# Low-mode Hartley convolution with learned filters, mode mixing and blur

A Trainium2 kernel in raw Bass, and a series of changes to it. Each change is traced through the code, then its result is given.

The kernel issues one instruction stream per engine and orders them only by counted semaphores. For each of 8 samples TensorE transforms the input in two stages with VectorE transposes between them, ScalarE turns a logit into filter gains `kb`, and TensorE and VectorE form coefficients, products, edge terms and mode sums by way of PSUM banks 6 and 7. GpSimd blurs the sums over the samples into `acc`, while VectorE adds the last sample's share. After that loop TensorE mixes the modes with `w_sb`, and `turn`, `to_columns` and `to_rows` build the blurred output. ScalarE and VectorE share the PSUM copies into `modes`, `cols` and `rows`, and the SP queue stores `rows`.

## The inputs

The reference program's inputs, by name, type and shape:

~~~text
x: float32 [8, 32, 128, 128]
L0_conv_conv_w: float32 [72, 32]
L0_conv_bn_gamma: float32 [72]
L0_conv_bn_beta: float32 [72]
L0_conv_bn_mean: float32 [72]
L0_conv_bn_var: float32 [72]
L0_conv_lamb_l: float32 [32]
L0_conv_lamb_h: float32 [32]
L0_conv_inside_all: float32 [32, 1, 1]
L1_conv_w1: float32 [32, 32, 20, 20]
~~~

## The kernel

This version passes the check below.

~~~python
from contextlib import ExitStack
import numpy as np
import concourse.bass as bass
from concourse import mybir
N, C, H = 8, 32, 128
MODES = 20
GROUPS, TAPS = 8, 9
J, Q, S = 4, 3, 2
SQ = S * Q
PLANE = SQ * MODES
HALFP = Q * MODES
HALF = 33
NW = 2 * HALF
NF = MODES + 1
TRIPLES = 12
BPAD = 32
REACH = 4
LOWER = 12
SLOTS = 12
EDGE = SLOTS - 1
LANES = MODES + 1
MAIN = EDGE * LANES
NTAB = MAIN + 9
FILTERS = GROUPS * TAPS
KROWS = FILTERS + 2
FREQ = ([2, 1, 0, 19, 18, 3, 4, 5, 15, 16, 17], [6, 7, 8, 12, 13, 14, 9, 10, 11, None, None])
FORWARD = ((2, -1), (5, 1), (0, 1), (6, 1))
MIRROR = ((2, 1), (10, -1), (5, -1), (8, -1))
DC_SLOT = 2
O_LT = 0
O_RU = O_LT + 2 * 64
O_BT = O_RU + 4 * 64
O_L = O_BT + N * N
O_EYE = O_L + 6 * 64
O_EX = O_EYE + 4 * C
O_TW = O_EX + J * PLANE
O_LH = O_TW + NW
O_TURN = O_LH + 3 * H
NC128 = O_TURN + S * Q * C
P_TAB = 0
P_OWN = 4 * NTAB
P_LH = P_OWN + 3 * C
P_BN = P_LH + 3 * C
NPAR = P_BN + 4
def frequency(s, j, q):
    a = min(Q * j + q, MODES // 2)
    return a if s == 0 else (MODES - a) % MODES
def column(s, b):
    return b if s == 0 else (MODES - b) % MODES
def channel_order():
    return np.array([2 * (g * 8 + t * 4 + i) + e for t in range(2) for g in range(2)
                     for e in range(2) for i in range(4)])
def gaussian():
    k = np.exp(-0.5 * np.arange(-REACH, REACH + 1, dtype=np.float32) ** 2)
    return (k / k.sum()).astype(np.float64)
def blur_matrix(n):
    k = gaussian()
    m = np.zeros((n, n))
    for o in range(n):
        for i in range(2 * REACH + 1):
            m[o, min(max(o + i - REACH, 0), n - 1)] += k[i]
    return m
def constants():
    th = 2 * np.pi / H
    h = np.arange(H)
    edge = np.zeros((2, H))
    edge[0, 1], edge[0, H - 1] = 1, -1
    edge[1, H - 2], edge[1, 0] = 1, -1
    taps = [(di, dj) for di in (-1, 0, 1) for dj in (-1, 0, 1)]
    lt = np.zeros((H, 2, 32))
    for half in range(2):
        for k, a in enumerate(FREQ[half]):
            if a is not None:
                lt[:, 0, half * SLOTS + k] = np.cos(th * a * h)
                lt[:, 1, half * SLOTS + k] = np.sin(th * a * h)
        lt[:, 0, half * SLOTS + EDGE] = edge[half]
    lt = np.tile(lt.reshape(H // 2, 2 * 64), (2, 1))
    ru = np.zeros((2, H, 2, 32))
    for lane in range(LANES):
        c, sn = np.cos(th * (lane % MODES) * h), np.sin(th * (lane % MODES) * h)
        ru[0, :, 0, lane], ru[1, :, 0, lane] = c, -sn
        ru[0, :, 1, lane], ru[1, :, 1, lane] = -sn, -c
    for e in range(2):
        ru[0, :, 0, LANES + e] = edge[e]
        ru[1, :, 1, LANES + e] = edge[e]
    ru = ru.reshape(2, 4, 32, 64).transpose(0, 2, 1, 3).reshape(64, 4 * 64)
    ru = np.tile(ru, (2, 1))
    ls = np.zeros((2, 2, 32, 6, 2, 32 * 2))
    for half in range(2):
        for ri in range(2):
            unit = 1 if ri == 0 else 1j
            for dj in (-1, 0, 1):
                for b in range(MODES):
                    eb = np.exp(1j * th * b)
                    terms = [(b, unit * eb ** dj)]
                    if ri == 0 and dj:
                        terms.append((LANES, 1) if dj < 0 else (LANES + 1, eb))
                    for lane, z in terms:
                        w = z * np.conj(eb)
                        f = (np.real(z), w.imag, -w.real) if half == 0 else (w.imag, np.real(z), -np.imag(z))
                        for k in range(3):
                            ls[half, ri, lane, dj + 1, 0, k * MODES + b] = f[k]
            unit = 1 if ri == 0 else -1j
            for di in (-1, 0, 1):
                for e in range(2):
                    for k0, a in enumerate(FREQ[half]):
                        if a is None:
                            continue
                        ea = np.exp(1j * th * a)
                        z = unit * ea ** di
                        w = z * np.conj(ea)
                        f = (np.real(z), w.imag, -w.real) if e == 0 else (w.imag, np.real(z), -np.imag(z))
                        for k in range(3):
                            ls[half, ri, e * EDGE + k0, 3 + di + 1, 1, k * MODES + a] = f[k]
    lsum = np.stack([ls[..., i, 0 if i < 3 else 1, :] for i in range(6)], -2).reshape(128, 6 * 64)
    eye = np.zeros((2, 2, C, 2, 2, C))
    for half in range(2):
        for sign in range(2):
            eye[half, :, :, half, sign, :] = np.eye(C) * (1 - 2 * sign)
    eye = eye.reshape(128, 4 * C)
    phi = lambda a: np.array([1, np.cos(th * a), np.sin(th * a)])
    ex = np.zeros((128, J, 2, Q, MODES))
    for j in range(J):
        half, (at, step) = j // 2, FORWARD[j]
        for q in range(Q):
            a0 = FREQ[half][at + step * q]
            for b0 in range(MODES):
                for (a, b), sign in (((a0, b0), (1, 1)), (((MODES - a0) % MODES, (MODES - b0) % MODES), (-1, 1))):
                    for k in range(3):
                        for pl in range(2):
                            ex[k * MODES + b, j, pl, q, b0] += sign[pl] * phi(a)[k]
                            ex[64 + k * MODES + a, j, pl, q, b0] += sign[pl] * phi(b)[k]
    ex = ex.reshape(128, J * PLANE)
    tab = np.zeros((KROWS, 2, 2, NTAB))
    for half in range(2):
        for k0, a in enumerate(FREQ[half]):
            if a is None:
                continue
            for lane in range(LANES):
                b = lane % MODES
                ea, eb = np.exp(1j * th * a), np.exp(1j * th * b)
                g = 1 - 1j * np.conj(ea) * np.conj(eb)
                at = k0 * LANES + lane
                for t, (di, dj) in enumerate(taps):
                    z = g * ea ** di * eb ** dj
                    tab[t:FILTERS:TAPS, half, 0, at] = z.real
                    tab[t:FILTERS:TAPS, half, 1, at] = -z.imag
                tab[FILTERS, half, 0, at], tab[FILTERS, half, 1, at] = g.real, -g.imag
                if a == 0 and b == 0:
                    tab[FILTERS + 1, half, 0, at] = 1
        for t, (di, dj) in enumerate(taps):
            if di == (-1, 1)[half]:
                tab[t:FILTERS:TAPS, half, :, MAIN + dj + 1] = 1
            if dj:
                tab[t:FILTERS:TAPS, half, :, MAIN + 3 + (0 if dj < 0 else 3) + di + 1] = 1
    kept = np.concatenate([np.arange(HALF), np.arange(H - HALF, H)])
    tw = np.zeros((2, 2, BPAD, H))
    for b in range(MODES):
        tw[0, 0, b], tw[0, 1, b] = np.cos(th * h * b), -np.sin(th * h * (b + 1))
        tw[1, 0, b], tw[1, 1, b] = -np.sin(th * h * b), -np.cos(th * h * (b + 1))
    rows = blur_matrix(H)
    tw = (tw.reshape(128, H) @ rows.T)[:, kept] * (0.5 / (H * H))
    tw[:, HALF] = 0
    lh = np.zeros((3, 128, H))
    for s in range(3):
        for a in range(MODES + 1):
            lh[s, s * NF + a] = rows @ np.cos(th * h * a)
            lh[s, 64 + s * NF + a] = rows @ np.sin(th * h * a)
    wide = np.zeros((128, NC128), np.float32)
    order = np.arange(C).reshape(C // 2, 2).T.reshape(-1)
    wide[:, O_LT:O_RU] = lt
    wide[:, O_RU:O_BT] = ru
    wide[:, O_BT:O_L] = blur_matrix(N).T.reshape(1, -1)
    wide[:, O_L:O_EYE] = lsum
    wide[:, O_EYE:O_EX] = eye
    wide[:, O_EX:O_TW] = ex
    wide[:, O_TW:O_LH] = tw
    wide[:, O_LH:O_TURN] = lh.reshape(3, 128, H // 2, 2).transpose(1, 0, 3, 2).reshape(128, -1)
    for s in range(S):
        for q in range(Q):
            at = O_TURN + (s * Q + (q if s == 0 else Q - 1 - q)) * C
            wide[q * C:(q + 1) * C, at:at + C] = blur_matrix(C).T[:, order]
    narrow = np.zeros((KROWS, P_LH), np.float32)
    narrow[:, P_TAB:P_OWN] = tab.reshape(KROWS, -1)
    group = channel_order() // (C // GROUPS)
    narrow[:FILTERS, P_OWN:P_OWN + C] = (np.arange(FILTERS) // TAPS)[:, None] == group[None]
    narrow[FILTERS, P_OWN + C:P_OWN + 2 * C] = 1
    narrow[FILTERS + 1, P_OWN + 2 * C:P_LH] = -1
    return wide, narrow
def hartley_conv_kernel(nc, x, wide, narrow, conv_wt, mix_w, out):
    fp32 = mybir.dt.float32
    ALU = mybir.AluOpType
    ACT = mybir.ActivationFunctionType
    HC = C // 2
    RING = 3
    def view(ap, *dims):
        return bass.AP(tensor=ap.tensor, offset=ap.offset, ap=[ap.ap[0], *[list(d) for d in dims]])
    def from_(n, least):
        return not isinstance(n, int) or n >= least
    ctx = ExitStack()
    with ctx:
        def sb(name, shape):
            return ctx.enter_context(nc.sbuf_tensor(name, shape, fp32))
        def sem(name):
            return ctx.enter_context(nc.semaphore(name))
        x_ring = sb("x_ring", [128, RING, HC, 2, H])
        k_wide = sb("k_wide", [128, NC128])
        k_tab = sb("k_tab", [KROWS, NPAR])
        conv_sb = sb("conv_sb", [C, FILTERS])
        w_sb = sb("w_sb", [128, S * Q * MODES, C])
        y_sb = sb("y_sb", [128, 2, 8, 4, 32])
        spec = sb("spec", [128, 2, SLOTS, 32])
        prod = sb("prod", [128, 2, EDGE, LANES])
        edges = sb("edges", [128, 6, 32])
        edges_t = sb("edges_t", [128, 6, C])
        basis = sb("basis", [128, C])
        bn = sb("bn", [KROWS, 6])
        gain = sb("gain", [KROWS, 3, C])
        gmask = sb("gmask", [KROWS, C])
        lf = sb("lf", [96, 1])
        kb = sb("kb", [KROWS, C])
        parts = sb("parts", [128, 2, 2, HALFP])
        spread = sb("spread", [128, N, PLANE])
        acc = sb("acc", [128, N, PLANE])
        idle = sb("idle", [128, 256])
        mixin = sb("mixin", [128, HALFP, J, 3, N])
        mixed = sb("mixed", [Q * C, N, S * J, BPAD])
        modes = sb("modes", [128, 2, (C + 2) * NF + 1])
        cols = sb("cols", [128, 2, TRIPLES, NW])
        rows = sb("rows", [128, 2, C // 2, 2, H])
        ps = ctx.enter_context(nc.psum_tensor("ps", [128, 8, 512], fp32))
        tables_in, turn_in, filter_in, sums_in, rest_in = map(
            sem, ("tables_in", "turn_in", "filter_in", "sums_in", "rest_in"))
        weights_in = [sem(f"weights_in{i}") for i in range(2)]
        x_in = [sem(f"x_in{i}") for i in range(2 * RING)]
        idle_ready, cleared = sem("idle_ready"), sem("cleared")
        s1_done, y_out, s2_done, spec_out = map(sem, ("s1_done", "y_out", "s2_done", "spec_out"))
        setup, root_done, logit_done, lf_done, kb_done, coef_done = map(
            sem, ("setup", "root_done", "logit_done", "lf_done", "kb_done", "coef_done"))
        edge_done, edges_out, prod_done, basis_done, basis_out, sums_done, parts_done = map(
            sem, ("edge_done", "edges_out", "prod_done", "basis_done", "basis_out", "sums_done", "parts_done"))
        spread_done, acc_done, last_share = map(sem, ("spread_done", "acc_done", "last_share"))
        zeroed, mixin_dve, mixin_act, mix_done, mixed_act, mixed_dve = map(
            sem, ("zeroed", "mixin_dve", "mixin_act", "mix_done", "mixed_act", "mixed_dve"))
        gaps_zero, turned, modes_act, modes_dve, t_done, cols_act, cols_dve = map(
            sem, ("gaps_zero", "turned", "modes_act", "modes_dve", "t_done", "cols_act", "cols_dve"))
        f_done, rows_act, rows_dve = map(sem, ("f_done", "rows_act", "rows_dve"))
        out_done = [sem(f"out_done{i}") for i in range(2)]
        B_Z, B_COEF, B_SMALL = 4, 6, 7
        AT_LOGIT, AT_BASIS, AT_SUM = 0, 16, 64
        B_T, B_F = 3, (5, 6, 7)
        B_TURN, B_MIX = 1, 5
        def const(offset, *dims):
            return view(k_wide[:, offset:offset + 1], *dims)
        block = ctx.enter_context(nc.Block())
        CHUNKS = [(s, r, 6 if s == 0 else 5) for s in range(3) for r in range(2)]
        PLACED = (1, 1, 2, 2, 3, 3)
        ROUND = 3
        @block.sync
        def _(sp):
            by_pair = x.rearrange("n (i e) (k r) w -> n (e k) i (r w)", e=2, r=2)
            def load(n, g):
                u = n % RING
                if n >= RING:
                    sp.wait_ge(s1_done, 2 * (n - RING) + g + 1)
                sp.dma_start(x_ring[:, u, 8 * g:8 * g + 8, :, :].rearrange("p i r w -> p i (r w)"),
                             by_pair[n, :, 8 * g:8 * g + 8, :]).then_inc(x_in[2 * u + g], 16)
            load(0, 0)
            sp.dma_start(k_wide[:, O_RU:O_BT], wide[:, O_RU:O_BT]).then_inc(turn_in, 16)
            load(0, 1)
            load(1, 0)
            sp.dma_start(k_tab[:, :], narrow).then_inc(filter_in, 16)
            sp.dma_start(conv_sb[:, :], conv_wt).then_inc(filter_in, 16)
            load(1, 1)
            sp.dma_start(k_wide[:, O_BT:O_TW], wide[:, O_BT:O_TW]).then_inc(sums_in, 16)
            load(2, 0)
            load(2, 1)
            part = S * Q * MODES // 2
            for n in range(3, N):
                for g in range(2):
                    load(n, g)
                if n < 5:
                    cut = slice((n - 3) * part, (n - 2) * part)
                    sp.dma_start(w_sb[:, cut, :], mix_w[:, cut, :]).then_inc(weights_in[n - 3], 16)
                if n == 5:
                    sp.dma_start(k_wide[:, O_TW:], wide[:, O_TW:]).then_inc(rest_in, 16)
            to_pair = out.rearrange("n (k g) h w -> n k (g h w)", g=2).rearrange("n k (q e) -> n q k e", e=2 * H)
            def store(n, u):
                for s in range(3):
                    sp.wait_ge(rows_act, n * ROUND + PLACED[2 * s])
                    sp.wait_ge(rows_dve, n * ROUND + PLACED[2 * s])
                    pairs = to_pair[bass.ds(n, 1), :, s:HC:3, :].rearrange("a q k e -> q (a k) e")
                    sp.dma_start(pairs, rows[:, u, s:HC:3, :, :].rearrange("q k r w -> q k (r w)")
                                 ).then_inc(out_done[u], 16)
            for n in range(2):
                store(n, n)
            with sp.Fori(1, N // 2) as it:
                for u in range(2):
                    store(it * 2 + u, u)
            for u in range(2):
                sp.wait_ge(out_done[u], 48 * (N // 2))
        @block.tensor
        def _(pe):
            def keep_busy(count):
                for _ in range(count):
                    nc.tensor.matmul(ps[:, 0, 0:256], idle[:, 0:128], idle[:, :], start=True, stop=True)
            def stage1(n, g):
                u = n % RING
                pe.wait_ge(x_in[2 * u + g], 16 * (n // RING + 1))
                if n > 0:
                    pe.wait_ge(y_out, 2 * (n - 1) + g + 1)
                for r in range(2):
                    for e in range(2):
                        rows_in = slice(64 * e, 64 * e + 64)
                        for t in range(2):
                            last = nc.tensor.matmul(ps[64 * t:64 * t + 64, 2 * g + e, :],
                                                    k_wide[rows_in, O_LT + 64 * r:O_LT + 64 * r + 64],
                                                    x_ring[rows_in, u, 8 * g + 4 * t:8 * g + 4 * t + 4, r, :],
                                                    start=(r == 0), stop=(r == 1))
                last.then_inc(s1_done, 1)
            def stage2(n, g):
                if n == 0 and g == 0:
                    pe.wait_ge(turn_in, 16)
                pe.wait_ge(y_out, 2 * n + g + 1)
                if n > 0 and g == 0:
                    pe.wait_ge(spec_out, n)
                for block_w in range(4):
                    for t in range(2):
                        rows_in = slice(64 * t, 64 * t + 64)
                        for half in range(2):
                            last = nc.tensor.matmul(
                                view(ps[64 * half:64 * half + 64, B_Z + t, 8 * g:8 * g + 1], (1, 8), (16, SLOTS)),
                                k_wide[rows_in, O_RU + 64 * block_w:O_RU + 64 * block_w + 64],
                                y_sb[rows_in, g, :, block_w, half * SLOTS:(half + 1) * SLOTS],
                                start=(block_w == 0), stop=(block_w == 3))
                last.then_inc(s2_done, 1)
            def logits(n):
                if n == 0:
                    pe.wait_ge(filter_in, 32)
                pe.wait_ge(spec_out, n + 1)
                if n > 0:
                    pe.wait_ge(parts_done, n)
                nc.tensor.matmul(ps[0:FILTERS, B_SMALL, AT_LOGIT:AT_LOGIT + 1], conv_sb[:, :],
                                 spec[0:C, n % 2, DC_SLOT, 0:1], start=True, stop=True).then_inc(logit_done, 1)
            def coefficients(n):
                pe.wait_ge(kb_done, n + 1)
                if n > 0:
                    pe.wait_ge(prod_done, n)
                for quad in range(4):
                    last = nc.tensor.matmul(ps[32 * quad:32 * quad + 32, B_COEF, 0:NTAB], kb[:, :],
                                            k_tab[:, P_TAB + quad * NTAB:P_TAB + (quad + 1) * NTAB],
                                            start=True, stop=True)
                last.then_inc(coef_done, 1)
            def edge_sums(n):
                if n == 0:
                    pe.wait_ge(sums_in, 16)
                pe.wait_ge(edges_out, n + 1)
                for k in range(3):
                    for side in range(2):
                        i = 3 * side + k
                        last = nc.tensor.matmul(ps[64 * side:64 * side + 64, B_SMALL, AT_BASIS:AT_BASIS + C],
                                                const(O_L + 64 * i, (1, 64)), edges_t[:, i, :],
                                                start=(k == 0), stop=(k == 2))
                last.then_inc(basis_done, 1)
            def mode_sums(n):
                pe.wait_ge(prod_done, n + 1)
                pe.wait_ge(basis_out, n + 1)
                u = n % 2
                def out_at(j, lo, hi):
                    return ps[32 * j:32 * j + 32, B_SMALL, AT_SUM + lo:AT_SUM + hi]
                def plus_minus(half, sign):
                    return const(O_EYE + (half * 2 + sign) * C, (1, C))
                for j in range(J):
                    at, step = FORWARD[j]
                    nc.tensor.matmul(out_at(j, 0, PLANE), plus_minus(j // 2, 0),
                                     view(prod[:, u, at, 0:1], (0, 2), (step * LANES, Q), (1, MODES)),
                                     start=True, stop=False)
                for pl in range(2):
                    for j in range(J):
                        at, step = MIRROR[j]
                        nc.tensor.matmul(out_at(j, pl * HALFP, (pl + 1) * HALFP), plus_minus(j // 2, 1 - pl),
                                         view(prod[:, u, at, MODES:MODES + 1], (step * LANES, Q), (-1, MODES)),
                                         start=False, stop=False)
                for j in range(J):
                    last = nc.tensor.matmul(out_at(j, 0, PLANE), basis[:, :], const(O_EX + j * PLANE, (1, PLANE)),
                                            start=False, stop=True)
                last.then_inc(sums_done, 1)
            pe.wait_ge(idle_ready, 1)
            keep_busy(6)
            pe.wait_ge(tables_in, 16)
            for n in range(N):
                stage1(n, 0)
                if n > 1:
                    edge_sums(n - 2)
                if n > 0:
                    stage2(n - 1, 1)
                if n > 1:
                    mode_sums(n - 2)
                stage1(n, 1)
                if n > 0:
                    logits(n - 1)
                stage2(n, 0)
                if n > 0:
                    coefficients(n - 1)
            stage2(N - 1, 1)
            edge_sums(N - 2)
            mode_sums(N - 2)
            logits(N - 1)
            keep_busy(2)
            coefficients(N - 1)
            keep_busy(3)
            edge_sums(N - 1)
            mode_sums(N - 1)
            pe.wait_ge(rest_in, 16)
            keep_busy(8)
            for half in weights_in:
                pe.wait_ge(half, 16)
            pe.wait_ge(mixin_dve, 1)
            pe.wait_ge(mixin_act, 1)
            for b in range(MODES):
                for q in range(Q):
                    at = (b % 8) * 2 * J * N
                    for s in range(S):
                        last = nc.tensor.matmul(
                            view(ps[q * C:(q + 1) * C, B_MIX + b // 8, at:at + 1], (1, 2 * J * N)),
                            w_sb[:, (s * Q + q) * MODES + b, :],
                            mixin[:, q * MODES + b, :, 1 - s:3 - s, :], start=(s == 0), stop=(s == 1))
                if b % 8 == 7 or b == MODES - 1:
                    last.then_inc(mix_done, 1)
            def turn(n):
                if from_(n, 1):
                    pe.wait_ge(modes_act, n)
                    pe.wait_ge(modes_dve, n)
                for s in range(S):
                    for j in range(J):
                        here = [q for q in range(Q) if (Q * j + q <= MODES // 2 if s == 0
                                                        else 0 < Q * j + q < MODES // 2)]
                        a = Q * j + here[0] if s == 0 else MODES - (Q * j + here[-1])
                        first = here[0] if s == 0 else Q - 1 - here[-1]
                        size = len(here) * C
                        for quad in range(4):
                            to = a + quad % 2
                            bank, slot = (0, to) if to < LOWER else (1, to - LOWER)
                            last = nc.tensor.matmul(
                                ps[32 * quad:32 * quad + 32, B_TURN + bank, slot * C:slot * C + size],
                                mixed[:, n, s * J + j, :],
                                k_wide[0:Q * C, O_TURN + (s * Q + first) * C:O_TURN + (s * Q + first) * C + size],
                                start=True, stop=True)
                last.then_inc(turned, 1)
            def await_modes(n):
                pe.wait_ge(modes_act, n + 1)
                pe.wait_ge(modes_dve, n + 1)
                if from_(n, 1):
                    pe.wait_ge(cols_act, n)
                    pe.wait_ge(cols_dve, n)
            def to_columns(n, u):
                for t in range(TRIPLES):
                    first = t // 6 * HC + t % 6 * 3
                    for half in (slice(0, 64), slice(64, 128)):
                        last = nc.tensor.matmul(ps[half, B_T + t // 6, (t % 6) * NW:(t % 6 + 1) * NW],
                                                modes[half, u, first * NF:first * NF + 64],
                                                k_wide[half, O_TW:O_TW + NW], start=True, stop=True)
                    if t in (5, TRIPLES - 1):
                        last.then_inc(t_done, 1)
            def to_rows(n, u, part, next_columns=False):
                if part == 0:
                    pe.wait_ge(cols_act, n + 1)
                    pe.wait_ge(cols_dve, n + 1)
                for k in range(3 * part, 3 * part + 3):
                    s, r, nt = CHUNKS[k]
                    if k >= 3:
                        pe.wait_ge(rows_dve if k % 2 == 0 else rows_act, n * ROUND + PLACED[k - 3])
                    elif from_(n, 1):
                        pe.wait_ge(rows_dve if k % 2 == 0 else rows_act, (n - 1) * ROUND + PLACED[k + 3])
                    if k == 2 and next_columns:
                        await_modes(n + 1)
                    for g in range(2):
                        last = nc.tensor.matmul(ps[64 * g:64 * g + 64, B_F[k % 3], 0:nt * NW],
                                                const(O_LH + s * H + r * H // 2, (1, H // 2)),
                                                cols[:, u, 6 * g:6 * g + nt, :], start=True, stop=True)
                    last.then_inc(f_done, 1)
            keep_busy(2)
            pe.wait_ge(gaps_zero, 1)
            pe.wait_ge(mixed_dve, 1)
            pe.wait_ge(mixed_act, 1)
            turn(0)
            keep_busy(2)
            await_modes(0)
            to_columns(0, 0)
            turn(1)
            for n in range(N):
                to_rows(n, n % 2, 0, next_columns=n + 1 < N)
                if n + 1 < N:
                    to_columns(n + 1, (n + 1) % 2)
                if n + 2 < N:
                    turn(n + 2)
                to_rows(n, n % 2, 1)
        def place_modes(copy, bank, u):
            lo, size = (0, LOWER) if bank == 0 else (LOWER, NF - LOWER)
            return copy(view(modes[:, u, lo:lo + 1], (NF, C), (1, size)),
                        view(ps[:, B_TURN + bank, 0:1], (1, C), (C, size)))
        def place_rows(copy, k, u):
            s, r, nt = CHUNKS[k]
            return copy(view(rows[:, u, s, r, 0:1], (3 * 2 * H, nt), (H - HALF, 2), (1, HALF)),
                        view(ps[:, B_F[k % 3], 0:1], (NW, nt), (HALF, 2), (1, HALF)))
        def unmix(copy, bank):
            b0, nb = bank * 8, min(8, MODES - bank * 8)
            copy(view(mixed[:, 0, 0, b0:b0 + 1], (BPAD, J), (S * J * BPAD, N), (1, nb)),
                 view(ps[0:Q * C, B_MIX + bank, 0:1], (2 * N, J), (1, N), (2 * J * N, nb)))
            skip = 0
            if bank == 0:
                skip = 1
                copy(view(mixed[:, 0, J, 0:1], (BPAD, J), (S * J * BPAD, N)),
                     view(ps[0:Q * C, B_MIX, N:N + 1], (2 * N, J), (1, N)))
            first, at = MODES - b0 - skip, N + skip * 2 * J * N
            return copy(view(mixed[:, 0, J, first:first + 1], (BPAD, J), (S * J * BPAD, N), (-1, nb - skip)),
                        view(ps[0:Q * C, B_MIX + bank, at:at + 1], (2 * N, J), (1, N), (2 * J * N, nb - skip)))
        def place_parts(copy, j):
            part = slice(C * j, C * j + C)
            return copy(view(mixin[part, 0, j, 0, 0:1], (N, 2), (J * 3 * N, Q * MODES), (1, N)),
                        view(acc[part, 0, 0:1], (Q * MODES, 2), (1, Q * MODES), (PLANE, N)))
        def place_minus_odd(j):
            part = slice(C * j, C * j + C)
            return nc.scalar.mul(view(mixin[part, 0, j, 2, 0:1], (J * 3 * N, Q * MODES), (1, N)),
                                 view(acc[part, 0, 0:1], (1, Q * MODES), (PLANE, N)), -1.0)
        @block.scalar
        def _(act):
            act.dma_start(k_wide[:, O_LT:O_RU], wide[:, O_LT:O_RU]).then_inc(tables_in, 16)
            def filters(n):
                act.wait_ge(logit_done, n + 1)
                nc.scalar.activation(lf[0:FILTERS, :], ps[0:FILTERS, B_SMALL, AT_LOGIT:AT_LOGIT + 1], ACT.Tanh,
                                     bias=bn[0:FILTERS, 5:6], scale=bn[0:FILTERS, 4:5]).then_inc(lf_done, 1)
                act.wait_ge(lf_done, n + 1)
                if n > 0:
                    act.wait_ge(coef_done, n)
                nc.scalar.mul(kb[:, :], gmask[:, :], lf[0:KROWS, :]).then_inc(kb_done, 1)
            def keep_basis(n):
                act.wait_ge(basis_done, n + 1)
                if n > 0:
                    act.wait_ge(sums_done, n)
                nc.scalar.copy(basis[:, :], ps[:, B_SMALL, AT_BASIS:AT_BASIS + C]).then_inc(basis_out, 1)
            def keep_parts(n):
                act.wait_ge(sums_done, n + 1)
                if n > 1:
                    act.wait_ge(acc_done, n - 1)
                nc.scalar.copy(view(parts[:, n % 2, 0, 0:1], (1, PLANE)),
                               ps[:, B_SMALL, AT_SUM:AT_SUM + PLANE]).then_inc(parts_done, 1)
            act.wait_ge(setup, 1)
            nc.scalar.activation(bn[:, 1:2], bn[:, 0:1], ACT.Sqrt).then_inc(root_done, 1)
            act.wait_ge(setup, 4)
            for n in range(N):
                if n > 0:
                    keep_basis(n - 1)
                    keep_parts(n - 1)
                filters(n)
            keep_basis(N - 1)
            keep_parts(N - 1)
            act.wait_ge(last_share, 1)
            act.wait_ge(zeroed, 2)
            for j in range(J):
                last = place_minus_odd(j)
            last.then_inc(mixin_act, 1)
            act.wait_ge(mix_done, 1)
            unmix(nc.scalar.copy, 0)
            act.wait_ge(mix_done, 3)
            unmix(nc.scalar.copy, 2).then_inc(mixed_act, 1)
            def modes_step(n, u):
                act.wait_ge(turned, n + 1)
                if from_(n, 2):
                    act.wait_ge(t_done, n * 2 - 2)
                place_modes(nc.scalar.copy, 0, u).then_inc(modes_act, 1)
            def cols_step(n, u):
                act.wait_ge(t_done, n * 2 + 1)
                nc.scalar.copy(cols[:, u, 0:6, :], ps[:, B_T, 0:6 * NW]).then_inc(cols_act, 1)
            def rows_step(n, u, it, chunks):
                if from_(it, 1) and chunks[0] < 3:
                    act.wait_ge(out_done[u], it * 48)
                for k in chunks:
                    act.wait_ge(f_done, n * 6 + k + 1)
                    place_rows(nc.scalar.copy, k, u).then_inc(
                        rows_act, 1)
            def write_step(n, u, it):
                rows_step(n, u, it, (0, 2))
                cols_step(n + 1, 1 - u)
                modes_step(n + 2, u)
                rows_step(n, u, it, (4,))
            modes_step(0, 0)
            cols_step(0, 0)
            modes_step(1, 1)
            for n in (0, 1):
                write_step(n, n, 0)
            with act.Fori(1, N // 2 - 1) as it:
                for u in range(2):
                    write_step(it * 2 + u, u, it)
            rows_step(N - 2, 0, N // 2 - 1, (0, 2))
            cols_step(N - 1, 1)
            rows_step(N - 2, 0, N // 2 - 1, (4,))
            rows_step(N - 1, 1, N // 2 - 1, (0, 2, 4))
        @block.vector
        def _(dve):
            tt = nc.vector.tensor_tensor
            nc.vector.memset(idle[:, :], 0.5).then_inc(idle_ready, 1)
            nc.vector.memset(lf[:, :], 1.0)
            nc.vector.memset(edges[:, :, :], 0.0).then_inc(cleared, 1)
            def turn_rows(n, g):
                dve.wait_ge(s1_done, 2 * n + g + 1)
                if n > 0:
                    dve.wait_ge(s2_done, 2 * (n - 1) + g + 1)
                nc.vector.transpose(view(y_sb[:, g, 0, 0, 0:1], (1, 1024)),
                                    view(ps[:, 2 * g, 0:1], (1, 1024))).then_inc(y_out, 1)
            def turn_columns(n):
                dve.wait_ge(s2_done, 2 * n + 2)
                if n > 1:
                    dve.wait_ge(prod_done, n - 1)
                nc.vector.transpose(view(spec[:, n % 2, 0, 0:1], (1, SLOTS * 32)),
                                    view(ps[:, B_Z, 0:1], (16, SLOTS), (512, 2), (1, 16))).then_inc(spec_out, 1)
            def products(n):
                u = n % 2
                dve.wait_ge(coef_done, n + 1)
                dve.wait_ge(spec_out, n + 1)
                if n > 0:
                    dve.wait_ge(edges_out, n)
                else:
                    dve.wait_ge(cleared, 1)
                tt(edges[:, 0:3, 0:LANES + 2], view(spec[:, u, EDGE, 0:1], (0, 3), (1, LANES + 2)),
                   view(ps[:, B_COEF, MAIN:MAIN + 1], (1, 3), (0, LANES + 2)), ALU.mult)
                tt(view(edges[:, 3, 0:1], (32, 3), (EDGE, 2), (1, EDGE)),
                   view(spec[:, u, 0, LANES:LANES + 1], (0, 3), (1, 2), (32, EDGE)),
                   view(ps[:, B_COEF, MAIN + 3:MAIN + 4], (1, 3), (3, 2), (0, EDGE)), ALU.mult).then_inc(edge_done, 1)
                dve.wait_ge(edge_done, n + 1)
                if n > 0:
                    dve.wait_ge(basis_done, n)
                nc.vector.transpose(view(edges_t[:, 0, 0:1], (1, 6 * 32)),
                                    view(edges[:, 0, 0:1], (1, 6 * 32))).then_inc(edges_out, 1)
                if n > 1:
                    dve.wait_ge(sums_done, n - 1)
                tt(prod[:, u, :, :], spec[:, u, 0:EDGE, 0:LANES],
                   view(ps[:, B_COEF, 0:1], (LANES, EDGE), (1, LANES)), ALU.mult).then_inc(prod_done, 1)
            turn_rows(0, 0)
            turn_rows(0, 1)
            dve.wait_ge(filter_in, 32)
            def bn_at(i):
                return k_tab[:, P_BN + i:P_BN + i + 1]
            def row_of(i):
                return k_tab[:, P_LH + i * C:P_LH + (i + 1) * C]
            def own(i):
                return k_tab[:, P_OWN + i * C:P_OWN + (i + 1) * C]
            nc.vector.tensor_scalar(bn[:, 0:1], bn_at(3), 1e-5, None, ALU.add).then_inc(setup, 1)
            nc.vector.scalar_tensor_tensor(gain[:, 0, :], row_of(2), 1.0, row_of(0), op0=ALU.add, op1=ALU.mult)
            tt(gain[:, 1, :], row_of(2), row_of(0), ALU.mult)
            nc.vector.scalar_tensor_tensor(gain[:, 2, :], row_of(1), 1.0, own(1), op0=ALU.add,
                                           op1=ALU.mult).then_inc(setup, 1)
            dve.wait_ge(setup, 2)
            tt(gain[:, 0, :], gain[:, 0, :], own(0), ALU.mult)
            tt(gain[:, 1, :], gain[:, 1, :], own(2), ALU.mult)
            dve.wait_ge(root_done, 1)
            nc.vector.reciprocal(bn[:, 2:3], bn[:, 1:2]).then_inc(setup, 1)
            dve.wait_ge(setup, 3)
            tt(bn[:, 3:4], bn[:, 2:3], bn_at(0), ALU.mult)
            tt(gmask[:, :], gain[:, 0, :], gain[:, 1, :], ALU.add).then_inc(cleared, 1)
            dve.wait_ge(cleared, 2)
            tt(gmask[:, :], gmask[:, :], gain[:, 2, :], ALU.add)
            nc.vector.tensor_scalar(bn[:, 4:5], bn[:, 3:4], 1.0 / (H * H), None, ALU.mult)
            tt(bn[:, 0:1], bn[:, 3:4], bn_at(2), ALU.mult).then_inc(cleared, 1)
            dve.wait_ge(cleared, 3)
            tt(bn[:, 5:6], bn_at(1), bn[:, 0:1], ALU.subtract).then_inc(setup, 1)
            for n in range(1, N):
                turn_rows(n, 0)
                turn_columns(n - 1)
                turn_rows(n, 1)
                products(n - 1)
            turn_columns(N - 1)
            products(N - 1)
            dve.wait_ge(acc_done, N - 1)
            dve.wait_ge(parts_done, N)
            share = blur_matrix(N)[:, N - 1]
            for k in np.flatnonzero(share):
                last = nc.vector.scalar_tensor_tensor(
                    acc[:, int(k), :], view(parts[:, 1, 0, 0:1], (1, PLANE)), float(share[k]), acc[:, int(k), :],
                    op0=ALU.mult, op1=ALU.add)
            last.then_inc(last_share, 1)
            dve.wait_ge(last_share, 1)
            dve.wait_ge(zeroed, 2)
            for j in range(J):
                last = place_parts(nc.vector.tensor_copy, j)
            last.then_inc(mixin_dve, 1)
            for quad in range(4):
                bank, slot = (1, NF - 1 - LOWER) if quad % 2 == 0 else (0, 0)
                last = nc.vector.memset(ps[32 * quad:32 * quad + 32, B_TURN + bank, slot * C:slot * C + C], 0.0)
            last.then_inc(gaps_zero, 1)
            dve.wait_ge(mix_done, 2)
            unmix(nc.vector.tensor_copy, 1).then_inc(mixed_dve, 1)
            def modes_step(n, u):
                dve.wait_ge(turned, n + 1)
                if from_(n, 2):
                    dve.wait_ge(t_done, n * 2 - 2)
                place_modes(nc.vector.tensor_copy, 1, u).then_inc(modes_dve, 1)
            def cols_step(n, u):
                dve.wait_ge(t_done, n * 2 + 2)
                nc.vector.tensor_copy(cols[:, u, 6:TRIPLES, :],
                                      ps[:, B_T + 1, 0:(TRIPLES - 6) * NW]).then_inc(cols_dve, 1)
            def rows_step(n, u, it, chunks):
                if from_(it, 1) and chunks[0] < 3:
                    dve.wait_ge(out_done[u], it * 48)
                for k in chunks:
                    dve.wait_ge(f_done, n * 6 + k + 1)
                    place_rows(nc.vector.tensor_copy, k, u).then_inc(
                        rows_dve, 1)
            def write_step(n, u, it):
                rows_step(n, u, it, (1,))
                cols_step(n + 1, 1 - u)
                modes_step(n + 2, u)
                rows_step(n, u, it, (3, 5))
            modes_step(0, 0)
            cols_step(0, 0)
            modes_step(1, 1)
            for n in (0, 1):
                write_step(n, n, 0)
            with dve.Fori(1, N // 2 - 1) as it:
                for u in range(2):
                    write_step(it * 2 + u, u, it)
            rows_step(N - 2, 0, N // 2 - 1, (1,))
            cols_step(N - 1, 1)
            rows_step(N - 2, 0, N // 2 - 1, (3, 5))
            rows_step(N - 1, 1, N // 2 - 1, (1, 3, 5))
        @block.gpsimd
        def _(pool):
            tt = nc.gpsimd.tensor_tensor
            nc.gpsimd.memset(mixin[:, :, :, :, :], 0.0)
            nc.gpsimd.memset(mixed[:, :, :, :], 0.0).then_inc(zeroed, 1)
            nc.gpsimd.memset(modes[:, :, :], 0.0)
            nc.gpsimd.memset(rows[:, :, :, :, :], 0.0).then_inc(zeroed, 1)
            pool.wait_ge(sums_in, 16)
            def spread_step(n):
                pool.wait_ge(parts_done, n + 1)
                lo = max(n - REACH, 0)
                src = view(parts[:, n % 2, 0, 0:1], (0, N - lo), (1, PLANE))
                weight = const(O_BT + n * N + lo, (1, N - lo), (0, PLANE))
                if n == 0:
                    tt(acc[:, :, :], src, weight, ALU.mult).then_inc(acc_done, 1)
                    return
                pool.wait_ge(acc_done, n)
                tt(spread[:, lo:, :], src, weight, ALU.mult).then_inc(spread_done, 1)
                pool.wait_ge(spread_done, n)
                tt(acc[:, lo:, :], acc[:, lo:, :], spread[:, lo:, :], ALU.add).then_inc(acc_done, 1)
            for n in range(N - 1):
                spread_step(n)
def kernel(**inputs):
    import concourse.bacc as bacc
    from concourse.bass_utils import run_bass_kernel_spmd
    wide, narrow = constants()
    order = channel_order()
    w1 = np.asarray(inputs["L1_conv_w1"])[order]
    a_at = np.array([[[frequency(s, j, q) for q in range(Q)] for s in range(S)] for j in range(J)])
    b_at = np.array([[column(s, b) for b in range(MODES)] for s in range(S)])
    mix_w = w1[:, :, a_at[:, :, :, None], b_at[None, :, None, :]]
    mix_w = mix_w.transpose(2, 0, 3, 4, 5, 1).reshape(J * C, S * Q * MODES, C)
    mix_w = np.ascontiguousarray(mix_w)
    def per_channel(a):
        return np.broadcast_to(np.asarray(a).reshape(C)[order], (KROWS, C))
    def per_filter(a):
        a = np.asarray(a).reshape(FILTERS, 1)
        return np.concatenate([a, a[:KROWS - FILTERS]], 0)
    narrow = np.concatenate(
        [narrow] + [per_channel(inputs[f"L0_conv_{k}"]) for k in ("lamb_l", "lamb_h", "inside_all")]
        + [per_filter(inputs[f"L0_conv_bn_{k}"]) for k in ("gamma", "beta", "mean", "var")], 1)
    arrays = {
        "x": np.ascontiguousarray(inputs["x"]),
        "wide": wide,
        "narrow": np.ascontiguousarray(narrow, dtype=np.float32),
        "conv_wt": np.ascontiguousarray(np.asarray(inputs["L0_conv_conv_w"]).T[order]),
        "mix_w": mix_w,
    }
    nc = bacc.Bacc("TRN2", target_bir_lowering=False, num_devices=1)
    args = [nc.dram_tensor(k, a.shape, mybir.dt.from_np(a.dtype), kind="ExternalInput").ap()
            for k, a in arrays.items()]
    out = nc.dram_tensor("out", (N, C, H, H), mybir.dt.float32, kind="ExternalOutput").ap()
    hartley_conv_kernel(nc, *args, out)
    result = run_bass_kernel_spmd(nc, [arrays], core_ids=[0])
    return result.results[0]["out"]
~~~

## The check

Each version is built for the chip and then run in the instruction-level simulator with its race detector on. The run must end, and the outputs must be finite and agree with the reference within bounds. A version can fail by a data race (a PSUM bank conflict among them), a semaphore race, a deadlock, NaN or inf, wrong values, a read of memory that it has not written, or a refusal by the build. The simulator fills memory that was never written with NaN and refuses most reads of bytes that still belong to an earlier tile.

## Change 1, to the kernel above

~~~diff
--- before.py
+++ after.py
@@ -244,17 +244,16 @@
             sem, ("zeroed", "mixin_dve", "mixin_act", "mix_done", "mixed_act", "mixed_dve"))
         gaps_zero, turned, modes_act, modes_dve, t_done, cols_act, cols_dve = map(
             sem, ("gaps_zero", "turned", "modes_act", "modes_dve", "t_done", "cols_act", "cols_dve"))
-        f_done, rows_act, rows_dve = map(sem, ("f_done", "rows_act", "rows_dve"))
+        cos_done, f_done, rows_act, rows_dve = map(sem, ("cos_done", "f_done", "rows_act", "rows_dve"))
         out_done = [sem(f"out_done{i}") for i in range(2)]
         B_Z, B_COEF, B_SMALL = 4, 6, 7
         AT_LOGIT, AT_BASIS, AT_SUM = 0, 16, 64
-        B_T, B_F = 3, (5, 6, 7)
+        B_T, B_F = 3, (0, 5, 6, 7)
         B_TURN, B_MIX = 1, 5
         def const(offset, *dims):
             return view(k_wide[:, offset:offset + 1], *dims)
         block = ctx.enter_context(nc.Block())
         CHUNKS = [(s, r, 6 if s == 0 else 5) for s in range(3) for r in range(2)]
-        PLACED = (1, 1, 2, 2, 3, 3)
         ROUND = 3
         @block.sync
         def _(sp):
@@ -287,8 +286,8 @@
             to_pair = out.rearrange("n (k g) h w -> n k (g h w)", g=2).rearrange("n k (q e) -> n q k e", e=2 * H)
             def store(n, u):
                 for s in range(3):
-                    sp.wait_ge(rows_act, n * ROUND + PLACED[2 * s])
-                    sp.wait_ge(rows_dve, n * ROUND + PLACED[2 * s])
+                    sp.wait_ge(rows_act, n * ROUND + s + 1)
+                    sp.wait_ge(rows_dve, n * ROUND + s + 1)
                     pairs = to_pair[bass.ds(n, 1), :, s:HC:3, :].rearrange("a q k e -> q (a k) e")
                     sp.dma_start(pairs, rows[:, u, s:HC:3, :, :].rearrange("q k r w -> q k (r w)")
                                  ).then_inc(out_done[u], 16)
@@ -462,23 +461,26 @@
                                                 k_wide[half, O_TW:O_TW + NW], start=True, stop=True)
                     if t in (5, TRIPLES - 1):
                         last.then_inc(t_done, 1)
-            def to_rows(n, u, part, next_columns=False):
-                if part == 0:
-                    pe.wait_ge(cols_act, n + 1)
-                    pe.wait_ge(cols_dve, n + 1)
-                for k in range(3 * part, 3 * part + 3):
-                    s, r, nt = CHUNKS[k]
-                    if k >= 3:
-                        pe.wait_ge(rows_dve if k % 2 == 0 else rows_act, n * ROUND + PLACED[k - 3])
-                    elif from_(n, 1):
-                        pe.wait_ge(rows_dve if k % 2 == 0 else rows_act, (n - 1) * ROUND + PLACED[k + 3])
-                    if k == 2 and next_columns:
-                        await_modes(n + 1)
-                    for g in range(2):
-                        last = nc.tensor.matmul(ps[64 * g:64 * g + 64, B_F[k % 3], 0:nt * NW],
-                                                const(O_LH + s * H + r * H // 2, (1, H // 2)),
-                                                cols[:, u, 6 * g:6 * g + nt, :], start=True, stop=True)
-                    last.then_inc(f_done, 1)
+            def row_part(i, half):
+                n, k = i // 6, i % 6
+                s, r, nt = CHUNKS[k]
+                rows_in = slice(64 * half, 64 * half + 64)
+                for g in range(2):
+                    last = nc.tensor.matmul(ps[64 * g:64 * g + 64, B_F[i % 4], 0:nt * NW],
+                                            k_wide[rows_in, O_LH + s * H + r * 64:O_LH + s * H + r * 64 + 64],
+                                            cols[rows_in, n % 2, 6 * g:6 * g + nt, :],
+                                            start=(half == 0), stop=(half == 1))
+                return last
+            def cosines(i):
+                if i % 6 == 0:
+                    pe.wait_ge(cols_act, i // 6 + 1)
+                    pe.wait_ge(cols_dve, i // 6 + 1)
+                if i >= 4:
+                    pe.wait_ge(rows_act if i % 2 == 0 else rows_dve, (i - 4) // 2 + 1)
+                row_part(i, 0).then_inc(cos_done, 1)
+            def sines(i):
+                pe.wait_ge(cos_done, i + 1)
+                row_part(i, 1).then_inc(f_done, 1)
             keep_busy(2)
             pe.wait_ge(gaps_zero, 1)
             pe.wait_ge(mixed_dve, 1)
@@ -489,12 +491,20 @@
             to_columns(0, 0)
             turn(1)
             for n in range(N):
-                to_rows(n, n % 2, 0, next_columns=n + 1 < N)
+                for k in range(4):
+                    cosines(6 * n + k)
+                    if n + k > 0:
+                        sines(6 * n + k - 1)
+                sines(6 * n + 3)
                 if n + 1 < N:
+                    await_modes(n + 1)
                     to_columns(n + 1, (n + 1) % 2)
                 if n + 2 < N:
                     turn(n + 2)
-                to_rows(n, n % 2, 1)
+                cosines(6 * n + 4)
+                cosines(6 * n + 5)
+                sines(6 * n + 4)
+            sines(6 * N - 1)
         def place_modes(copy, bank, u):
             lo, size = (0, LOWER) if bank == 0 else (LOWER, NF - LOWER)
             return copy(view(modes[:, u, lo:lo + 1], (NF, C), (1, size)),
@@ -502,7 +512,7 @@
         def place_rows(copy, k, u):
             s, r, nt = CHUNKS[k]
             return copy(view(rows[:, u, s, r, 0:1], (3 * 2 * H, nt), (H - HALF, 2), (1, HALF)),
-                        view(ps[:, B_F[k % 3], 0:1], (NW, nt), (HALF, 2), (1, HALF)))
+                        view(ps[:, B_F[(2 * u + k) % 4], 0:1], (NW, nt), (HALF, 2), (1, HALF)))
         def unmix(copy, bank):
             b0, nb = bank * 8, min(8, MODES - bank * 8)
             copy(view(mixed[:, 0, 0, b0:b0 + 1], (BPAD, J), (S * J * BPAD, N), (1, nb)),
~~~

The change splits each `to_rows` matmul into two 64-partition halves, `cosines` and `sines`, accumulated in one bank, and rotates `B_F` over four banks including bank 0. Two things are to be checked: whether the waits in `cosines(i)` hold until `place_rows` has read chunk `i - 4`, and whether `B_F[(2 * u + k) % 4]` in `place_rows` is the bank that `row_part` filled for that chunk.

Chunk `i` is `6 * n + k`; ScalarE copies `k` 0, 2, 4 and VectorE 1, 3, 5, each in rising order. Chunk `i - 4` is therefore copy `(i - 4) // 2 + 1` of its engine: for `i` = 9, chunk 5 is VectorE's third copy and the wait asks `rows_dve` for 3. The wait stands before the `start=True` half, so no bank is overwritten unread. It can be met, because `sines(i - 4)` is always issued before `cosines(i)`, and `f_done` rises only there, in order of `i`; the `to_columns` and `turn` that the copying engines await between chunks are issued earlier too.

`row_part` fills `B_F[i % 4]`. Modulo 4, `6 * n + k` equals `2 * n + k`, where only the parity of `n` counts, so `(2 * u + k) % 4` agrees: `n` = 3, `k` = 1 gives 3 both ways.

Both halves meet in that bank. The Trainium skill's PSUM page forbids two row tiles in one bank at once, and `cos_done` at `i + 1` separates them. Bank 0's older readers, the VectorE transposes, were awaited through `y_out` at 16.

Verdict: it passes the check.

Result: the version passed the check.

## Change 2, to the kernel above

~~~diff
--- before.py
+++ after.py
@@ -22,7 +22,7 @@
 MAIN = EDGE * LANES
 NTAB = MAIN + 9
 FILTERS = GROUPS * TAPS
-KROWS = FILTERS + 2
+KROWS = 80
 FREQ = ([2, 1, 0, 19, 18, 3, 4, 5, 15, 16, 17], [6, 7, 8, 12, 13, 14, 9, 10, 11, None, None])
 FORWARD = ((2, -1), (5, 1), (0, 1), (6, 1))
 MIRROR = ((2, 1), (10, -1), (5, -1), (8, -1))
@@ -97,6 +97,8 @@
                         terms.append((LANES, 1) if dj < 0 else (LANES + 1, eb))
                     for lane, z in terms:
                         w = z * np.conj(eb)
+                        f = ((z.real if dj or lane < LANES else 0, w.imag, -w.real) if half == 0
+                             else (w.imag, np.real(z), -np.imag(z)))
                         f = (np.real(z), w.imag, -w.real) if half == 0 else (w.imag, np.real(z), -np.imag(z))
                         for k in range(3):
                             ls[half, ri, lane, dj + 1, 0, k * MODES + b] = f[k]
@@ -218,6 +220,7 @@
         gain = sb("gain", [KROWS, 3, C])
         gmask = sb("gmask", [KROWS, C])
         lf = sb("lf", [96, 1])
+        warm = sb("warm", [KROWS, 1])
         kb = sb("kb", [KROWS, C])
         parts = sb("parts", [128, 2, 2, HALFP])
         spread = sb("spread", [128, N, PLANE])
@@ -547,6 +550,8 @@
                                ps[:, B_SMALL, AT_SUM:AT_SUM + PLANE]).then_inc(parts_done, 1)
             act.wait_ge(setup, 1)
             nc.scalar.activation(bn[:, 1:2], bn[:, 0:1], ACT.Sqrt).then_inc(root_done, 1)
+            act.wait_ge(root_done, 1)
+            nc.scalar.activation(warm[:, :], bn[:, 1:2], ACT.Tanh)
             act.wait_ge(setup, 4)
             for n in range(N):
                 if n > 0:
~~~

The change sets `KROWS` to 80, adds a `Tanh` activation from `bn` into a new buffer `warm`, and inserts an assignment to `f` ahead of the existing one. Two things are to be checked: whether rows 74 to 79 of `kb` and `k_tab` are written, finite and add zero in `coefficients`, and whether the `warm` activation reads `bn[:, 1:2]` only after the `Sqrt` result has landed.

With `KROWS` at 80, `narrow` has 80 rows: `per_channel` broadcasts to 80, and `per_filter` appends `a[:8]` to 72 rows, so one DMA fills all of `k_tab` with finite values. In rows 74 to 79 the three masks at `P_OWN` are zero, since only rows below `FILTERS`, row 72 and row 73 are set; `gain` and `gmask` are zero there. `lf` has 96 rows set to 1.0 and Tanh rewrites only 72, so `kb` rows 74 to 79 become 0 times 1. `tab` is zero in those rows as well, and each adds 0 times 0 in `coefficients`.

The Sqrt writes `bn[:, 1:2]` and carries `.then_inc(root_done, 1)`, its only increment. `act.wait_ge(root_done, 1)` stands between it and the Tanh, so the result has landed when `warm` is computed. No later line writes that column, and `warm` has no reader.

The inserted `f` is overwritten by the next line before `ls` takes it, so the tables are unchanged.

Verdict: it passes the check.

Result: the version passed the check.

## Change 3, on top of change 2

This one passes the check and is taken as given; a later change starts from it.

~~~diff
--- before.py
+++ after.py
@@ -67,6 +67,7 @@
     edge[0, 1], edge[0, H - 1] = 1, -1
     edge[1, H - 2], edge[1, 0] = 1, -1
     taps = [(di, dj) for di in (-1, 0, 1) for dj in (-1, 0, 1)]
+    lt = np.zeros((H, 2, 2, 16))
     lt = np.zeros((H, 2, 32))
     for half in range(2):
         for k, a in enumerate(FREQ[half]):
@@ -97,8 +98,6 @@
                         terms.append((LANES, 1) if dj < 0 else (LANES + 1, eb))
                     for lane, z in terms:
                         w = z * np.conj(eb)
-                        f = ((z.real if dj or lane < LANES else 0, w.imag, -w.real) if half == 0
-                             else (w.imag, np.real(z), -np.imag(z)))
                         f = (np.real(z), w.imag, -w.real) if half == 0 else (w.imag, np.real(z), -np.imag(z))
                         for k in range(3):
                             ls[half, ri, lane, dj + 1, 0, k * MODES + b] = f[k]
~~~

## Change 4, on top of change 3

~~~diff
--- before.py
+++ after.py
@@ -67,7 +67,6 @@
     edge[0, 1], edge[0, H - 1] = 1, -1
     edge[1, H - 2], edge[1, 0] = 1, -1
     taps = [(di, dj) for di in (-1, 0, 1) for dj in (-1, 0, 1)]
-    lt = np.zeros((H, 2, 2, 16))
     lt = np.zeros((H, 2, 32))
     for half in range(2):
         for k, a in enumerate(FREQ[half]):
@@ -549,8 +548,6 @@
                                ps[:, B_SMALL, AT_SUM:AT_SUM + PLANE]).then_inc(parts_done, 1)
             act.wait_ge(setup, 1)
             nc.scalar.activation(bn[:, 1:2], bn[:, 0:1], ACT.Sqrt).then_inc(root_done, 1)
-            act.wait_ge(root_done, 1)
-            nc.scalar.activation(warm[:, :], bn[:, 1:2], ACT.Tanh)
             act.wait_ge(setup, 4)
             for n in range(N):
                 if n > 0:
~~~

The change removes the first of two assignments to `lt`, and removes the `Tanh` activation into `warm` together with the ScalarE wait on `root_done` before it. Two things are to be checked: whether every later reader of `bn` is still ordered after its writer by `root_done` or `setup`, and whether `lt` has shape `(H, 2, 32)` and `warm` has no reader left.

Sqrt still carries `.then_inc(root_done, 1)`, and the other reader of `bn[:, 1:2]`, VectorE's `reciprocal`, stands behind its own `dve.wait_ge(root_done, 1)`. The same wait orders VectorE's later write of `bn[:, 0:1]` after the Sqrt has read that column. The `reciprocal` raises `setup` to 3, which VectorE awaits before `bn[:, 3:4]`; `cleared` 2 orders that write before columns 4 and 0 are made from it, `cleared` 3 orders column 0 before column 5 is made from it, and the write of `bn[:, 5:6]` raises `setup` to 4. ScalarE waits for `setup` 4 before `filters(0)` reads columns 4 and 5. That count cannot be reached before `root_done` is 1, so the removed ScalarE wait ordered nothing else.

The remaining line makes `lt` `np.zeros((H, 2, 32))`. The loop's highest last index is `half * SLOTS + EDGE` = 12 + 11 = 23, inside 32, and 128 times 64 elements reshape to 64 by 128. `warm` keeps its allocation of one word per partition, but its only writer is gone and no instruction reads it, so no unwritten memory is read.

Verdict: it passes the check.

Result: the version passed the check.

## Change 5, to the kernel above

~~~diff
--- before.py
+++ after.py
@@ -67,6 +67,7 @@
     edge[0, 1], edge[0, H - 1] = 1, -1
     edge[1, H - 2], edge[1, 0] = 1, -1
     taps = [(di, dj) for di in (-1, 0, 1) for dj in (-1, 0, 1)]
+    lt = np.zeros((H, 2, 2, 16))
     lt = np.zeros((H, 2, 32))
     for half in range(2):
         for k, a in enumerate(FREQ[half]):
@@ -549,10 +550,10 @@
             nc.scalar.activation(bn[:, 1:2], bn[:, 0:1], ACT.Sqrt).then_inc(root_done, 1)
             act.wait_ge(setup, 4)
             for n in range(N):
+                filters(n)
                 if n > 0:
                     keep_basis(n - 1)
                     keep_parts(n - 1)
-                filters(n)
             keep_basis(N - 1)
             keep_parts(N - 1)
             act.wait_ge(last_share, 1)
~~~

The change moves `filters(n)` ahead of `keep_basis(n - 1)` and `keep_parts(n - 1)` in the ScalarE loop, and adds an assignment to `lt` before the existing one. Two things are to be checked: whether `logits(n)` can raise `logit_done` to `n + 1` before `keep_parts(n - 1)` raises `parts_done` to `n`, and whether `lt` has shape `(H, 2, 32)` when the `FREQ` loop fills it.

`filters(1)` waits for `logit_done` 2, which only `logits(1)` gives, in TensorE's iteration 2. That `logits(1)` waits for `parts_done` 1, which comes from `keep_parts(0)`, now behind `filters(1)` on ScalarE. TensorE stops even earlier: iteration 2 issues `stage1(2, 0)`, `edge_sums(0)`, `stage2(1, 1)` and then `mode_sums(0)`. There `prod_done` 1 is met, since sample 0's coefficients went through, but `basis_out` is 0 and must be 1.

The circle closes in three steps. ScalarE sits at `logit_done` 2 with the count at 1. TensorE sits at `basis_out` 1, ahead of `logits(1)`. The one increment of `basis_out` it needs is in `keep_basis(0)`, behind ScalarE's wait. VectorE then stays in `turn_rows(2, 1)` at `s1_done` 6, with 5 groups done, and GpSimd at `parts_done` 1.

The first `lt` is replaced by `np.zeros((H, 2, 32))` before the `FREQ` loop fills it, so the table is sound. The engines never leave their waits, and the run does not end.

Verdict: it deadlocks.

Result: the version deadlocked.

~~~text
DeadlockException: Deadlock detected!
simulate(): machine quiescent with 42 timeline(s) still parked — deadlock:
  core 0 I-1699: parked on SemWait { wait: SyncWait { sync_type: semaphore, id: 121, ant_name: Some("logit_done"), wait_mode: sem_ge_imm, wait_value: Some(2), wait_reg: None }, receive_overhead_ns: 8 }
  core 0 I-1701: parked on DeviceAcquire { device: Engine { engine: Activation, component: WAIT_STAGE }, role: OTHER, parts: DeviceParts { mask: 65535, mode: 0 } }
  core 0 I-1958: parked on SemWait { wait: SyncWait { sync_type: semaphore, id: 115, ant_name: Some("s1_done"), wait_mode: sem_ge_imm, wait_value: Some(6), wait_reg: None }, receive_overhead_ns: 11 }
[cut]
~~~
